# A change to a kernel

A Trainium2 kernel in raw Bass. Each change is traced through the code before it is run; then its result is given, and at the end why.

## The inputs

The reference program's inputs, by name, type and shape:

~~~text
x: float32 [64, 64, 128]
ctx_1024: float32 [64, 64, 128]
L0_attn_w_qkv: float32 [384, 128]
L0_attn_w_out: float32 [128, 128]
L0_xattn_q_w: float32 [128, 128]
L0_xattn_q_b: float32 [128]
L0_xattn_k_w: float32 [128, 128]
L0_xattn_k_b: float32 [128]
L0_xattn_v_w: float32 [128, 128]
L0_xattn_v_b: float32 [128]
L0_xattn_o_w: float32 [128, 128]
L0_xattn_o_b: float32 [128]
L0_ffn_router_w: float32 [128, 8]
L0_ffn_w1: float32 [8, 128, 128]
L0_ffn_w2: float32 [8, 128, 128]
L0_ffn_shared_gate_up: float32 [128, 256]
L0_ffn_shared_down: float32 [128, 128]
L0_ffn_shared_gate_w: float32 [128, 1]
~~~

## The kernel

This version passes the check below. Parts that the changes do not touch are left out, as marked.

~~~python
from contextlib import ExitStack
import numpy as np
import concourse.bass as bass
from concourse import mybir
ALU = mybir.AluOpType
ACT = mybir.ActivationFunctionType
F32 = mybir.dt.float32
F16 = mybir.dt.float16
BF16 = mybir.dt.bfloat16
AX_X = mybir.AxisListType.X
P = 128
D = 128
H, DH, S = 16, 8, 64
TOKENS = 64 * S
TILES = 4
G = TILES * P
NG = TOKENS // G
E = 8
PAIRS = H // 2
# ... lines 20 to 23 left out
W_SCALE = 256.0
# ... lines 25 to 27 left out
W_GATE, W_UP = W_1 + E, W_1 + E + 1
W_2 = W_UP + 1
W_DOWN = W_2 + E
W_OA = W_DOWN + 1
W_OB = W_OA + 4
NW = W_OB + 4
NW16 = W_UP + 1
# ... lines 35 to 43 stand in the diff
        def sb(name, shape, dt=F32):
            return ctx.enter_context(nc.sbuf_tensor(name, shape, dt))
        def sem(name):
            return ctx.enter_context(nc.semaphore(name))
        w = sb("w", [P, NW, D])
# ... lines 49 to 55 stand in the diff
        masks = sb("masks", [P, 4, S], BF16)
        den_ones = sb("den_ones", [P, 8, 32])
# ... lines 58 to 61 left out
        seg = sb("seg", [P, TILES, E])
        xt = sb("xt", [P, G])
        ct = sb("ct", [P, G])
        xn = sb("xn", [P, TILES, D])
        xt16, ct16 = sb("xt16", [P, 2, G], F16), sb("ct16", [P, 2, G], F16)
# ... lines 67 to 71 left out
        v_block = {a: sb("v_block" + a, [P, TILES, PAIRS, 32]) for a in "AB"}
# ... lines 73 to 85 left out
        mean_var = sb("mean_var", [P, TILES, 2])
        rstd = sb("rstd", [P, TILES])
        veps = sb("veps", [P, TILES])
        eps = sb("eps", [P, TILES])
        x1 = sb("x1", [P, TILES, D])
        x1b = sb("x1b", [P, TILES, D])
# ... lines 92 to 94 left out
        x3 = sb("x3", [P, TILES, D])
        logit = sb("logit", [P, TILES, E + 1])
        top = sb("top", [P, TILES, 8])
        small = [sb(f"small{k}", [P, TILES, E]) for k in range(6)]
        col = [sb(f"col{k}", [P, TILES]) for k in range(4)]
        gate = sb("gate", [P, TILES, E + 1])
        act_h = sb("act_h", [P, 2, G])
        sh_h = sb("sh_h", [P, G])
        moe_sum = sb("moe_sum", [P, TILES, D])
        bank = [ctx.enter_context(nc.psum_tensor(f"bank{i}", [P, 512], F32)) for i in range(BANKS)]
        scratch = {a: nc.dram_tensor("split_" + a, [4, P, G], F16).ap() for a in "AB"}
        score_bank, t_bank = bank[0:2], bank[2:4]
        ctx_bank, y_bank, den_bank, side_bank = bank[4], bank[5], bank[6], bank[7]
        expert_bank = bank[4:6]
        def per_attention(name):
# ... lines 110 to 119 stand in the diff
        xt_in, ct_in, xn_in, stored = sem("xt_in"), sem("ct_in"), sem("xn_in"), sem("stored")
        q_written, k_written = per_attention("q_written"), per_attention("k_written")
        v_written, v_placed = per_attention("v_written"), per_attention("v_placed")
# ... lines 123 to 125 left out
        roped_ready, rope_sum_ready = sem("roped_ready"), sem("rope_sum_ready")
# ... lines 127 to 131 left out
        ctx_written, ctx_kept = per_attention("ctx_written"), per_attention("ctx_kept")
# ... lines 133 to 138 left out
        res_ready, rstd_ready, normed = ({a: sem(name + a) for a in norms}
                                         for name in ("res_ready", "rstd_ready", "normed"))
        stats_ready, var_ready = ({a: sem(name + a) for a in norms} for name in ("stats_ready", "var_ready"))
        veps_ready = {a: sem("veps_ready" + a) for a in norms}
        biased = sem("biased")
        logits_written, logit_ready, exp_ready = sem("logits_written"), sem("logit_ready"), sem("exp_ready")
# ... lines 145 to 151 stand in the diff
            step(0, a=True, b=False, c=False, nxt=True)
            step(1, a=True, b=True, c=False, nxt=True)
            with eng.Fori(2, NG - 1) as n:
                step(n, a=True, b=True, c=True, nxt=True)
            step(NG - 1, a=True, b=True, c=True, nxt=False)
            step(NG, a=False, b=True, c=True, nxt=False)
            step(NG + 1, a=False, b=False, c=True, nxt=False)
        @block.sync
        def _(sp):
            sp.dma_start(xt[:], x_t[0]).then_inc(first_in, 16)
            sp.dma_start(w[:, 0:W_QB], weights[:, 0:W_QB]).then_inc(first_in, 16)
            sp.dma_start(ident[:], c_ident).then_inc(first_in, 16)
# ... lines 164 to 170 stand in the diff
                sp.dma_start(xn[:], x[0]).then_inc(xn_in, 16)
            def expert_loads():
                sp.dma_start(rw[:], router).then_inc(experts_in, 16)
                sp.dma_start(w[:, W_1:W_OA], weights[:, W_1:W_OA]).then_inc(experts_in, 16)
            def carry(n):
                if not isinstance(n, int):
                    sp.sem_inc(carried, 1)
            def stack_rows(a, part):
                base, order, rows, done = ((0, (0, 0, 1), q_rows, scores_stacked) if part == "q" else
                                           (2, (0, 1, 0), k_rows, t_stacked))
                for s, hl in enumerate(order):
                    src = scratch[a][base + hl].rearrange("(g r) t -> r g t", g=4)
                    sp.dma_start(rows[a][32 * s:32 * s + 32], src).then_inc(done[a], 16)
            def stack_blocks(a, part):
                base, order, blocks, done = ((0, (0, 0, 1), q_block, t_stacked) if part == "q" else
                                             (2, (0, 1, 0), k_block, scores_stacked))
                for s, hl in enumerate(order):
                    src = scratch[a][base + hl].rearrange("(g r) t -> r g t", g=4)
                    for r in range(4):
                        sp.dma_start(blocks[a][32 * s + 8 * r:32 * s + 8 * r + 8, :, r, :],
                                     src[8 * r:8 * r + 8]).then_inc(done[a], 16)
# ... lines 192 to 199 left out
            def step(n, a, b, c, nxt):
# ... lines 201 to 245 left out
                if nxt:
# ... lines 247 to 250 left out
                    carry(n)
                    sp.dma_start(ct[:], ctx_t[n + 1]).then_inc(ct_in, 16)
                if a:
                    sp.wait_ge(split_ready["B"], 2 * n + 2)
                    carry(n)
                    spill("B", "q")
                    sp.wait_ge(spilled["B"], 32 * n + 32)
# ... lines 258 to 263 stand in the diff
            spill("A", "k")
            sp.wait_ge(zeroed["A"], ZERO_FILLS)
# ... lines 266 to 268 left out
            other_loads()
            stack_rows("A", "k")
# ... lines 271 to 277 stand in the diff
            pool.memset(half_neg[:], -0.5).then_inc(pool_const, 1)
            pool.memset(eps[:], EPS).then_inc(pool_const, 1)
            pool.memset(seg[:], 1.0).then_inc(pool_const, 1)
            pool.wait_ge(pool_const, 3)
            pool.memset(seg[:, :, 0:1], 0.0).then_inc(pool_const, 1)
# ... lines 283 to 289 stand in the diff
                    .then_inc(rope_sum_ready, 1)
                pool.wait_ge(rope_sum_ready, 2 * n + k)
                pool.wait_ge(hi_ready["B"], 2 * n + k)
                pool.tensor_tensor(split[part + "B"][:, 1, :], rope_sum[:], split[part + "B"][:, 0, :],
                                   ALU.subtract).then_inc(split_ready["B"], 1)
            def inverse_root(n, j):
                pool.wait_ge(var_ready[j], 4 * n + 4)
# ... lines 297 to 305 stand in the diff
                if nxt:
                    pool.wait_ge(xt_hi, n + 2)
                    pool.tensor_tensor(xt16[:, 1, :], xt[:], xt16[:, 0, :], ALU.subtract).then_inc(xt_split, 1)
                if a:
                    pool.wait_ge(ct_hi, n + 1)
                    pool.tensor_tensor(ct16[:, 1, :], ct[:], ct16[:, 0, :], ALU.subtract).then_inc(ct_split, 1)
                if not b and not c:
                    pool.wait_ge(loaded, 16 * N_LOADS)
# ... lines 314 to 319 left out
                    pool.wait_ge(res_ready["B"], m + 1)
                if a:
# ... lines 322 to 333 stand in the diff
                pe.matmul(dst, weights16[:, 0, slot, :], moving16[:, 0, :], start=True, stop=False)
                pe.matmul(dst, weights16[:, 0, slot, :], moving16[:, 1, :], start=False, stop=False)
                return pe.matmul(dst, weights16[:, 1, slot, :], moving16[:, 0, :], start=False, stop=True)
            def project(slot, moving):
                return three_products(side_bank[:, :], w16, slot, moving)
            def project_rows(dst, source16, moving16):
                width = moving16[0].shape[-1]
                for t in range(TILES):
# ... lines 342 to 345 left out
                    mm = pe.matmul(out, source16[:, 1, tokens], moving16[0], start=False, stop=True)
# ... lines 347 to 349 left out
            def turn(dst, source):
                for t in range(TILES):
                    mm = pe.transpose(dst[:, t * P:(t + 1) * P], source(t), ident[:])
                return mm
            def half_scores(dst, t, half, a, rows, blocks, mask):
# ... lines 355 to 359 left out
                for gg in range(2):
                    g = 2 * half + gg
                    for b in range(2):
                        lo = t * P + 64 * b
                        mm = pe.matmul(dst[64 * b:64 * b + 64, gg * 256:gg * 256 + 256],
# ... lines 365 to 373 left out
            def turn_maxima(n, a):
                pe.wait_ge(max_ready[a], 8 * n + 8)
                for t in range(TILES):
                    mm = pe.transpose(side_bank[0:H, t * P:(t + 1) * P], neg_max[a][:, t, :], ident[:])
# ... lines 378 to 405 left out
            def spread_sums(n, a, u):
# ... lines 407 to 410 left out
                for k in range(4):
                    for part in (inv_hi, inv_lo):
                        mm = pe.matmul(y_bank[:, k * P:(k + 1) * P], spread[:, 4 * u + k, :], part[:],
                                       start=(part is inv_hi), stop=(part is inv_lo))
                mm.then_inc(spread_written[a], 1)
            def out_project(n, a, slot):
                pe.wait_ge(ctx_s_ready[a], 2 * n + 2)
                for t in range(TILES):
                    for i in range(2):
                        for b in range(2):
                            mm = pe.matmul(y_bank[64 * b:64 * b + 64, t * P:(t + 1) * P],
# ... lines 422 to 424 left out
            def expert(n, e):
                if e < E:
                    pe.wait_ge(silu_ready, (E + 1) * n + e + 1)
                    source = act_h[:, e % 2, :]
                else:
                    pe.wait_ge(sh_ready, n + 1)
                    source = sh_h[:]
                if e == 0:
                    pe.wait_ge(ctx_kept["B"], 2 * n + 2)
                elif e == 1:
                    pe.wait_ge(res_ready["B"], n + 1)
                elif e < 6:
                    pe.wait_ge(expert_added, (E + 1) * n + e - 1)
                elif e < 8:
                    pe.wait_ge(expert_added, (E + 1) * n + e)
                out_bank = expert_bank[e % 2 if e < 7 else e - 7]
                for t in range(TILES):
                    mm = pe.matmul(out_bank[:, t * P:(t + 1) * P], source[:, t * P:(t + 1) * P],
                                   w[:, W_2 + e, :], start=True, stop=True)
                mm.then_inc(expert_written, 1)
            def hidden(n, e):
                if e >= 2:
                    pe.wait_ge(silu_ready, (E + 1) * n + e - 1)
                three_products(t_bank[e % 2][:, :], w16, W_1 + e, x2t16).then_inc(h_written, 1)
            def up(n):
                pe.wait_ge(silu_ready, (E + 1) * n + E)
                three_products(t_bank[1][:, :], w16, W_UP, x2t16).then_inc(up_written, 1)
            def step(n, a, b, c, nxt):
                m, k = n - 1, n - 2
# ... lines 454 to 465 stand in the diff
                        pe.wait_ge(max_ready["A"], 8 * n + 8)
                    scores(m, "B", 0)
                if nxt:
# ... lines 469 to 477 stand in the diff
                    expert(k, 2)
                    hidden(k, 4)
                if nxt:
                    pe.wait_ge(split_ready["A"], 2 * n + 3)
                    project(W_KA, xt16).then_inc(k_written["A"], 1)
# ... lines 483 to 499 left out
                if a:
                    pe.wait_ge(t_stacked["A"], STACK * n + STACK)
                    if c:
                        pe.wait_ge(silu_ready, (E + 1) * k + 6)
# ... lines 504 to 521 left out
                if b:
                    if a:
                        pe.wait_ge(probs_ready["A"], 8 * n + 8)
                    elif c:
                        pe.wait_ge(expert_added, (E + 1) * k + 6)
# ... lines 527 to 532 left out
                if b:
                    t_scores(m, "B", 1)
                    if a:
                        pe.wait_ge(ctx_kept["A"], 2 * n + 2)
                        pe.wait_ge(inv_step["A"], 2 * n + 1)
                    context(m, "B", 0)
# ... lines 539 to 544 stand in the diff
                    context(m, "B", 1)
                if a:
# ... lines 547 to 554 left out
                if a:
                    pe.wait_ge(roped_ready, 4 * n + 2)
                    project_v(W_VB, ct16).then_inc(v_written["B"], 1)
                if c:
                    if b:
# ... lines 560 to 565 stand in the diff
                    spread_sums(m, "B", 0)
                if a:
# ... lines 568 to 576 stand in the diff
                    pe.wait_ge(v_placed["B"], 2 * n + 2)
# ... lines 578 to 584 stand in the diff
                        pe.wait_ge(max_ready["B"], 8 * m + 8)
                    else:
                        pe.wait_ge(max_ready["A"], 8 * n + 8)
                    scores(n + 1, "A", 0)
                if a:
                    pe.wait_ge(roped_ready, 4 * n + 3)
# ... lines 591 to 598 stand in the diff
                    expert(k, 7)
                if nxt:
                    scores(n + 1, "A", 2)
                if c:
                    if b:
                        pe.wait_ge(res_ready["B"], m + 1)
                    expert(k, 8)
                if nxt:
                    pe.wait_ge(roped_ready, 4 * n + 4)
                    project_v(W_VA, xt16).then_inc(v_written["A"], 1)
                if b:
                    pe.wait_ge(normed["B"], m + 1)
# ... lines 611 to 613 left out
                if b:
# ... lines 615 to 617 left out
                    project_rows(den_bank, x2t16, (rw16[:, 0, :], rw16[:, 1, :])).then_inc(logits_written, 1)
                if c:
                    pe.wait_ge(expert_added, (E + 1) * k + E + 1)
# ... lines 621 to 623 left out
            project(W_QA, xt16).then_inc(q_written["A"], 1)
            pe.wait_ge(split_ready["A"], 1)
            project(W_KA, xt16).then_inc(k_written["A"], 1)
            pe.wait_ge(split_ready["A"], 2)
            project_v(W_VA, xt16).then_inc(v_written["A"], 1)
            pe.wait_ge(v_placed["A"], 2)
            pe.wait_ge(zeroed["A"], ZERO_FILLS)
            pe.wait_ge(scores_stacked["A"], STACK)
            for t in range(TILES):
# ... lines 633 to 646 stand in the diff
                for half in range(2):
                    act.wait_ge(t_written[a], 8 * n + 2 * t + half + 1)
                    act.activation(probs[:, t % 2, half * 512:half * 512 + 512], t_bank[half][:, :],
                                   ACT.Exp, scale=SCALE).then_inc(probs_ready[a], 1)
            def keep_context(n, a, u):
                act.wait_ge(ctx_written[a], 2 * n + u + 1)
                act.copy(ctx_raw[a][:, 2 * u:2 * u + 2, :].rearrange("p t c -> p (t c)"), ctx_bank[:, :])\
                   .then_inc(ctx_kept[a], 1)
            def load_table(function):
                act.activation(warm[:], half_neg[:, 0:1], function).then_inc(warm_written, 1)
            def silu(n, e):
                act.wait_ge(h_written, (E + 1) * n + e + 1)
                if e >= 2:
                    act.wait_ge(expert_written, (E + 1) * n + e - 1)
                act.activation(act_h[:, e % 2, :], t_bank[e % 2][:, :], ACT.Silu,
                               scale=1 / W_SCALE).then_inc(silu_ready, 1)
            def step(n, a, b, c, nxt):
                m, k = n - 1, n - 2
                if nxt:
                    act.wait_ge(v_written["A"], n + 1)
                    if not isinstance(n, int):
                        act.sem_inc(carried_act, 1)
# ... lines 669 to 689 stand in the diff
                        act.wait_ge(v_written["B"], n)
                    act.copy(ct16[:, 0, :], ct[:]).then_inc(ct_hi, 1)
                if nxt:
                    act.wait_ge(k_written["A"], n + 2)
                    hi_part("k")
                if c:
                    silu(k, 4)
                    silu(k, 5)
# ... lines 698 to 702 left out
                    exps(n, "A", 0)
                    exps(n, "A", 1)
                    act.wait_ge(probs_used["A"], 4 * n + 1)
                    exps(n, "A", 2)
                    keep_context(n, "A", 0)
                    act.wait_ge(probs_used["A"], 4 * n + 2)
                    exps(n, "A", 3)
# ... lines 710 to 712 left out
                    exps(m, "B", 0)
# ... lines 714 to 718 left out
                    exps(m, "B", 1)
                if b:
                    act.wait_ge(probs_used["B"], 4 * m + 1)
                    exps(m, "B", 2)
                if a:
# ... lines 724 to 726 left out
                    act.copy(split["kB"][:, 0, :], rope_sum[:]).then_inc(hi_ready["B"], 1)
                if b:
                    keep_context(m, "B", 0)
                    act.wait_ge(probs_used["B"], 4 * m + 2)
                    exps(m, "B", 3)
                    if c:
                        load_table(ACT.Silu)
                    keep_context(m, "B", 1)
                if c:
                    silu(k, 6)
                    silu(k, 7)
# ... lines 738 to 755 stand in the diff
            act.wait_ge(first_in, 48)
            weight_hi(W_QA, W_QB)
            act.copy(xt16[:, 0, :], xt[:]).then_inc(xt_hi, 1)
            act.wait_ge(q_written["A"], 1)
# ... lines 760 to 765 stand in the diff
            weight_hi(W_1, NW16)
            act.activation(rw16[:, 0, :], rw[:], ACT.Copy, scale=W_SCALE).then_inc(w_hi_ready, 1)
            steps(step, act)
        @block.vector
        def _(dve):
            def lo_part(part):
                buf = split[part + "A"]
# ... lines 773 to 796 stand in the diff
                    dve.wait_ge(scores_written[a], 8 * n + 2 * t + half + 1)
                    dve.tensor_reduce(
                        neg_max[a][:, t, :].rearrange("p (r g) -> p g r", r=4)[:, 2 * half:2 * half + 2, :],
                        score_bank[half][:, :].rearrange("p (g r k) -> p g r k", g=2, k=S),
                        AX_X, ALU.max, negate=True).then_inc(max_ready[a], 1)
            def inverse_sums(n, a):
                dve.wait_ge(probs_used[a], 4 * n + 4)
                dve.reciprocal(inv_den[:], den_bank[:, 0:P]).then_inc(inv_step[a], 1)
                dve.wait_ge(inv_step[a], 2 * n + 1)
                dve.tensor_tensor(inv_own[:], inv_den[:], own_head[:], ALU.mult).then_inc(inv_step[a], 1)
# ... lines 807 to 809 left out
                dve.tensor_tensor(inv_lo[:], inv_own[:], inv_hi[:], ALU.subtract).then_inc(inv_ready[a], 1)
            def normalise(n, a, u):
                tiles = slice(2 * u, 2 * u + 2)
                dve.wait_ge(ctx_kept[a], 2 * n + u + 1)
                dve.wait_ge(spread_written[a], 2 * n + u + 1)
                dve.tensor_tensor(ctx_n[:, tiles].rearrange("p t i r q -> p (t i r q)"), y_bank[:, :],
                                  ctx_raw[a][:, tiles, :].rearrange("p t c -> p (t c)"),
                                  ALU.mult).then_inc(ctx_n_ready[a], 1)
                dve.wait_ge(ctx_n_ready[a], 2 * n + u + 1)
                dve.tensor_tensor(ctx_s[:, tiles], ctx_n[:, tiles, :, 0, :], ctx_n[:, tiles, :, 1, :],
                                  ALU.add).then_inc(ctx_s_ready[a], 1)
            def statistics(n, j, source):
                for t in range(TILES):
                    dve.bn_stats(stats[:, t, :], source[:, t, :]).then_inc(stats_ready[j], 1)
                dve.wait_ge(stats_ready[j], 4 * n + 4)
                if not isinstance(n, int):
                    dve.sem_inc(carried, 1)
                for t in range(TILES):
                    dve.bn_aggr(mean_var[:, t, :], stats[:, t, :]).then_inc(var_ready[j], 1)
            def normed_rows(n, j, source, dst):
                dve.wait_ge(rstd_ready[j], n + 1)
                for t in range(TILES):
                    ins = dve.tensor_scalar(dst[:, t, :], source[:, t, :], mean_var[:, t, 0:1],
                                            rstd[:, t:t + 1], ALU.subtract, ALU.mult)
                ins.then_inc(normed[j], 1)
            def add_residual(n, j, residual):
                dve.wait_ge(y_written[j], n + 1)
                dve.tensor_tensor(res[:].rearrange("p t d -> p (t d)"), y_bank[:, :],
                                  residual[:].rearrange("p t d -> p (t d)"), ALU.add)\
                   .then_inc(res_ready[j], 1)
                dve.wait_ge(res_ready[j], n + 1)
# ... lines 841 to 880 stand in the diff
                dve.wait_ge(up_written, n + 1)
                dve.scalar_tensor_tensor(out=sh_h[:], in0=t_bank[1][:, :], scalar=1 / W_SCALE,
                                         in1=act_h[:, E % 2, :], op0=ALU.mult, op1=ALU.mult)\
                   .then_inc(sh_ready, 1)
            def add_expert(n, e):
                if e > 0:
                    dve.wait_ge(expert_added, (E + 1) * n + e)
                dve.wait_ge(expert_written, (E + 1) * n + e + 1)
                before = x2 if e == 0 else moe_sum
                for t in range(TILES):
                    ins = dve.scalar_tensor_tensor(
                        out=moe_sum[:, t, :], in0=expert_bank[e % 2 if e < 7 else e - 7][:, t * P:(t + 1) * P],
                        scalar=gate[:, t, e:e + 1], in1=before[:, t, :], op0=ALU.mult, op1=ALU.add)
                ins.then_inc(expert_added, 1)
            def step(n, a, b, c, nxt):
# ... lines 896 to 933 left out
                if a:
                    normed_rows(n, "A", res, x1)
                if b:
# ... lines 937 to 957 stand in the diff
                    shared_hidden(k)
                if b:
                    dve.wait_ge(biased, m + 1)
                    add_residual(m, "B", x1b)
                if c:
                    add_expert(k, 7)
                if b:
                    normed_rows(m, "B", res, x2)
                if nxt:
# ... lines 967 to 986 stand in the diff
                                         in1=w16[:, 0, first:last, :], op0=ALU.mult, op1=ALU.subtract)\
                   .then_inc(w_split, 1)
            def turned_lo(n, a, source, dst):
                dve.wait_ge(x_hi[a], n + 1)
                dve.tensor_tensor(dst[:, 1, :], source[:, :], dst[:, 0, :], ALU.subtract)\
                   .then_inc(xt_ready[a], 1)
            def zero_fills(a):
                dve.memset(q_rows[a][96:128], 0.0).then_inc(zeroed[a], 1)
                dve.memset(k_rows[a][96:128], 1.0).then_inc(zeroed[a], 1)
                dve.memset(v_block[a][:], 0.0).then_inc(zeroed[a], 1)
            dve.memset(k_block["A"][:], 0.0).then_inc(zeroed["A"], 1)
# ... lines 998 to 1000 left out
            lo_part("q")
# ... lines 1002 to 1010 stand in the diff
            for t in range(TILES):
# ... lines 1012 to 1017 stand in the diff
            dve.wait_ge(w_hi_ready, 4)
            weight_lo(W_1, NW16)
            dve.scalar_tensor_tensor(out=rw16[:, 1, :], in0=rw[:], scalar=W_SCALE, in1=rw16[:, 0, :],
                                     op0=ALU.mult, op1=ALU.subtract).then_inc(w_split, 1)
            steps(step, dve)
def constants():
    half = DH // 2
    freq = 1.0 / 10000.0 ** (np.arange(half, dtype=np.float32) / half)
    angle = np.arange(S, dtype=np.float32)[None, :] * np.float32(freq)[:, None]
    cos, sin = np.cos(angle).astype(np.float32), np.sin(angle).astype(np.float32)
    rope = np.concatenate([np.tile(np.concatenate([cos, cos]), (H, 1)),
                           np.tile(np.concatenate([-sin, sin]), (H, 1))], axis=1)
    rope = rope / np.float32(W_SCALE)
    masks = np.zeros((P, 4, S), np.float32)
# ... lines 1032 to 1034 left out
    den_ones = np.zeros((P, TILES, 2, 2, TILES, 2, 2), np.float32)
# ... lines 1036 to 1046 left out
    return dict(rope=rope, c_ident=np.eye(P, dtype=np.float32),
                c_masks=masks.astype(mybir.dt.np(BF16)), c_den_ones=den_ones.reshape(P, 8, 32),
                c_spread=spread.reshape(P, 8, P), c_own_head=own_head.reshape(P, P))
def kernel(**inputs):
# ... lines 1051 to 1057 left out
    def out_slices(m):
# ... lines 1059 to 1062 left out
        return slots.reshape(4, P, D)
    q_w, k_w, v_w = a["L0_xattn_q_w"], a["L0_xattn_k_w"], a["L0_xattn_v_w"]
    gate_up = a["L0_ffn_shared_gate_up"]
    slots = [a["L0_attn_w_qkv"][i * D:(i + 1) * D].T for i in range(3)]
    slots += [q_w.T, swap_halves(q_w).T, k_w.T, swap_halves(k_w).T, v_w.T]
    slots += [*a["L0_ffn_w1"], gate_up[:, :D], gate_up[:, D:], *a["L0_ffn_w2"], a["L0_ffn_shared_down"]]
# ... lines 1069 to 1081 stand in the diff
           for k, v in arrays.items()}
    out = nc.dram_tensor("out", (NG, P, TILES, D), F32, kind="ExternalOutput").ap()
    decoder_layer(nc, out=out, **aps)
    result = run_bass_kernel_spmd(nc, [{"in_" + k: v for k, v in arrays.items()}], core_ids=[0])
    got = result.results[0]["out"]
    return np.ascontiguousarray(got.transpose(0, 2, 1, 3)).reshape(S, S, D)
~~~

## The check

Each version is built for the chip and then run in the instruction-level simulator with its race detector on. The run must end, and the outputs must be finite and agree with the reference within bounds. A version can fail by a data race, a semaphore race, a deadlock, NaN or inf, wrong values, a read of memory that it has not written, or a refusal by the build. The simulator fills memory that was never written with NaN and refuses most reads of bytes that still belong to an earlier tile.

## Change 1, to the kernel above

~~~diff
--- before.py
+++ after.py
@@ -35,9 +35,9 @@
 ROUTER = 16
 ROWS, BLOCKS = 16 * 3, 16 * 12
 STACK = ROWS + BLOCKS
-N_LOADS = 8
+N_LOADS = 9
 ZERO_FILLS = 5
-def decoder_layer(nc, x, x_t, ctx_t, weights, router, row_consts, biases, c_ident, c_masks,
+def decoder_layer(nc, x, x_t, ctx_t, weights, router, row_consts, v_biases, biases, c_ident, c_masks,
                   c_den_ones, c_spread, c_own_head, out):
     ctx = ExitStack()
     with ctx:
@@ -49,7 +49,9 @@
         w16 = sb("w16", [P, 2, NW16, D], F16)
         rw = sb("rw", [P, E + 1])
         rw16 = sb("rw16", [P, 2, E + 1], F16)
-        rows3 = sb("rows3", [P, 3, D])
+        rows3 = sb("rows3", [P, 2, D])
+        v_bias = sb("v_bias", [P, 2, P])
+        out_bias = sb("out_bias", [P, 1, D])
         bias = sb("bias", [P, 4])
         bias_s = sb("bias_s", [P, 4])
         ident = sb("ident", [P, P])
@@ -110,10 +112,11 @@
             return {a: sem(name + a) for a in "AB"}
         loaded, pool_const = sem("weights_loaded"), sem("pool_const")
         zeroed = per_attention("zeroed")
-        carried, carried_act = sem("waits_carried"), sem("waits_carried_act")
+        carried, carried_act, carried_pool = (sem("waits_carried" + e) for e in ("", "_act", "_pool"))
         warm_written = sem("warm_written")
         w_hi_ready, w_split = sem("w_hi_ready"), sem("w_split")
-        bias_scaled = sem("bias_scaled")
+        bias_scaled, v_bias_projected, out_bias_ready = (sem("bias_scaled"), sem("v_bias_projected"),
+                                                         sem("out_bias_ready"))
         xt_hi, xt_split, ct_hi, ct_split = sem("xt_hi"), sem("xt_split"), sem("ct_hi"), sem("ct_split")
         x_hi = per_attention("x_hi")
         first_in, experts_in = sem("first_in"), sem("experts_in")
@@ -145,7 +148,6 @@
         router_step, gates_ready = sem("router_step"), sem("gates_ready")
         h_written, silu_ready = sem("h_written"), sem("silu_ready")
         up_written, sh_ready = sem("up_written"), sem("sh_ready")
-        x3_free = sem("x3_free")
         expert_written, expert_added = sem("expert_written"), sem("expert_added")
         block = ctx.enter_context(nc.Block())
         def steps(step, eng):
@@ -164,7 +166,7 @@
             def other_loads():
                 sp.dma_start(w[:, W_QB:W_1], weights[:, W_QB:W_1]).then_inc(loaded, 16)
                 sp.dma_start(w[:, W_OA:NW], weights[:, W_OA:NW]).then_inc(loaded, 16)
-                for dst, src in ((rows3, row_consts), (bias, biases), (masks, c_masks), (den_ones, c_den_ones),
+                for dst, src in ((rows3, row_consts), (v_bias, v_biases), (bias, biases), (masks, c_masks), (den_ones, c_den_ones),
                                  (spread, c_spread), (own_head, c_own_head)):
                     sp.dma_start(dst[:], src).then_inc(loaded, 16)
                 sp.dma_start(ct[:], ctx_t[0]).then_inc(ct_in, 16)
@@ -258,6 +260,10 @@
                     carry(n)
                     stack_rows("B", "q")
                     stack_blocks("B", "q")
+                if c:
+                    sp.wait_ge(normed["C"], n - 1)
+                    carry(n)
+                    sp.dma_start(out[n - 2], x3[:]).then_inc(stored, 16)
             sp.wait_ge(split_ready["A"], 1)
             spill("A", "q")
             sp.wait_ge(split_ready["A"], 2)
@@ -271,7 +277,9 @@
             stack_blocks("A", "q")
             expert_loads()
             sp.wait_ge(zeroed["B"], ZERO_FILLS)
+            sp.sem_inc(stored, 16)
             steps(step, sp)
+            sp.wait_ge(stored, 16 * NG + 16)
         @block.gpsimd
         def _(pool):
             pool.memset(q_block["A"][:], 0.0).then_inc(zeroed["A"], 1)
@@ -283,7 +291,6 @@
             pool.wait_ge(xt_hi, 1)
             pool.tensor_tensor(xt16[:, 1, :], xt[:], xt16[:, 0, :], ALU.subtract).then_inc(xt_split, 1)
             pool.memset(q_block["B"][:], 0.0).then_inc(zeroed["B"], 1)
-            pool.sem_inc(x3_free, 1)
             def rope_sum_and_lo(n, part, k):
                 pool.wait_ge(roped_ready, 4 * n + 2 * k)
                 pool.tensor_tensor(rope_sum[:], roped[:, 0, :], roped[:, 1, :], ALU.add)\
@@ -297,9 +304,18 @@
                 pool.tensor_tensor(veps[:], mean_var[:, :, 1], eps[:], ALU.add).then_inc(veps_ready[j], 1)
                 pool.wait_ge(veps_ready[j], n + 1)
                 pool.tensor_tensor(rstd[:], veps[:], half_neg[:], ALU.pow).then_inc(rstd_ready[j], 1)
+            def normed_group(n):
+                pool.wait_ge(rstd_ready["C"], n + 1)
+                if not isinstance(n, int):
+                    pool.sem_inc(carried_pool, 1)
+                for t in range(TILES):
+                    ins = pool.tensor_scalar(x3[:, t, :], moe_sum[:, t, :], mean_var[:, t, 0:1],
+                                             rstd[:, t:t + 1], ALU.subtract, ALU.mult)
+                ins.then_inc(normed["C"], 1)
             def bias_residual(n):
+                pool.wait_ge(out_bias_ready, 1)
                 pool.wait_ge(normed["A"], n + 1)
-                pool.tensor_tensor(x1b[:], x1[:], rows3[:, 1:2, :].to_broadcast([P, TILES, D]), ALU.add)\
+                pool.tensor_tensor(x1b[:], x1[:], out_bias[:].to_broadcast([P, TILES, D]), ALU.add)\
                     .then_inc(biased, 1)
             def step(n, a, b, c, nxt):
                 m, k = n - 1, n - 2
@@ -322,12 +338,11 @@
                     bias_residual(n)
                 if c:
                     inverse_root(k, "C")
-                    pool.wait_ge(normed["C"], k + 1)
-                    pool.dma_start(out[k], x3[:]).then_inc(stored, 16)
                     pool.wait_ge(stored, 16 * k + 16)
-                    pool.sem_inc(x3_free, 1)
+                    if not isinstance(n, int):
+                        pool.sem_inc(carried_pool, 1)
+                    normed_group(k)
             steps(step, pool)
-            pool.wait_ge(stored, 16 * NG)
         @block.tensor
         def _(pe):
             def three_products(dst, weights16, slot, moving16):
@@ -454,12 +469,14 @@
                 if c:
                     hidden(k, 0)
                     hidden(k, 1)
+                if c:
+                    expert(k, 0)
+                    hidden(k, 2)
+                    expert(k, 1)
+                    hidden(k, 3)
                 if a and b:
                     pe.wait_ge(v_placed["A"], 2 * n + 2)
                     turn_maxima(n, "A")
-                if c:
-                    expert(k, 0)
-                    hidden(k, 2)
                 if b:
                     pe.wait_ge(scores_stacked["B"], STACK * m + STACK)
                     if a:
@@ -469,9 +486,6 @@
                     pe.wait_ge(xt_split, n + 2)
                     pe.wait_ge(max_t_ready["A"], n + 1)
                     project(W_QA, xt16).then_inc(q_written["A"], 1)
-                if c:
-                    expert(k, 1)
-                    hidden(k, 3)
                 if b:
                     scores(m, "B", 1)
                 if c:
@@ -539,6 +553,8 @@
                 if a:
                     if c:
                         pe.wait_ge(expert_added, (E + 1) * k + 6)
+                    if not b:
+                        pe.wait_ge(out_bias_ready, 1)
                     spread_sums(n, "A", 0)
                 if b:
                     t_scores(m, "B", 2)
@@ -560,6 +576,9 @@
                         pe.wait_ge(probs_ready["B"], 8 * m + 8)
                     hidden(k, 6)
                     hidden(k, 7)
+                    if b:
+                        pe.wait_ge(ctx_kept["B"], 2 * m + 2)
+                    expert(k, 6)
                 if b:
                     if a:
                         pe.wait_ge(res_ready["A"], n + 1)
@@ -568,9 +587,7 @@
                     pe.wait_ge(normed["A"], n + 1)
                     turn(den_bank, lambda t: x1[:, t, :]).then_inc(x_turned["A"], 1)
                 if c:
-                    if b:
-                        pe.wait_ge(ctx_kept["B"], 2 * m + 2)
-                    expert(k, 6)
+                    hidden(k, 8)
                 if b:
                     spread_sums(m, "B", 1)
                 if a:
@@ -578,7 +595,7 @@
                     pe.wait_ge(xt_ready["A"], n + 1)
                     project(W_QB, x1t16).then_inc(q_written["B"], 1)
                 if c:
-                    hidden(k, 8)
+                    up(k)
                 if nxt:
                     pe.wait_ge(scores_stacked["A"], STACK * n + 2 * STACK)
                     if b:
@@ -591,8 +608,6 @@
                     project(W_QBR, x1t16).then_inc(q_written["B"], 1)
                 if nxt:
                     scores(n + 1, "A", 1)
-                if c:
-                    up(k)
                 if b:
                     out_project(m, "B", W_OB)
                 if c:
@@ -633,14 +648,24 @@
                 scores(0, "A", t)
             turn_maxima(0, "A")
             pe.wait_ge(zeroed["B"], ZERO_FILLS)
+            pe.wait_ge(loaded, 16 * N_LOADS)
+            for i in range(2):
+                mm = pe.matmul(y_bank[:, 0:D], v_bias[:, i, :], w[:, W_OB + 2 * i, :],
+                               start=(i == 0), stop=(i == 1))
+            mm.then_inc(v_bias_projected, 1)
             pe.wait_ge(w_split, 2)
-            pe.wait_ge(loaded, 16 * N_LOADS)
             steps(step, pe)
         @block.scalar
         def _(act):
             def hi_part(part):
                 act.activation(split[part + "A"][:, 0, :], side_bank[:, :], ACT.Copy, scale=1 / W_SCALE)\
                    .then_inc(hi_ready["A"], 1)
+            def place_v(a):
+                for b in range(2):
+                    act.activation(v_block[a][64 * b:64 * b + 64, :, :, 16 * b:16 * b + 16],
+                                   side_bank[64 * b:64 * b + 64, :].rearrange("p (t c d) -> p t c d",
+                                                                              t=TILES, d=16),
+                                   ACT.Copy, scale=1 / W_SCALE).then_inc(v_placed[a], 1)
             def maxima(a):
                 act.copy(neg_max_t[a][:], side_bank[0:H, :]).then_inc(max_t_ready[a], 1)
             def exps(n, a, t):
@@ -669,21 +694,20 @@
                     act.dma_start(xt[:], x_t[n + 1]).then_inc(xt_in, 16)
                 if c:
                     silu(k, 0)
+                    silu(k, 1)
+                if nxt:
+                    act.wait_ge(xt_in, 16 * n + 16)
+                    act.copy(xt16[:, 0, :], xt[:]).then_inc(xt_hi, 1)
+                if c:
+                    silu(k, 2)
+                    silu(k, 3)
                 if a:
                     act.wait_ge(max_turned["A"], n + 1)
                     maxima("A")
-                if nxt:
-                    act.wait_ge(xt_in, 16 * n + 16)
-                    act.copy(xt16[:, 0, :], xt[:]).then_inc(xt_hi, 1)
-                if c:
-                    silu(k, 1)
                 if nxt:
                     act.wait_ge(spilled["A"], 32 * n + 32)
                     act.wait_ge(q_written["A"], n + 2)
                     hi_part("q")
-                if c:
-                    silu(k, 2)
-                    silu(k, 3)
                 if a:
                     act.wait_ge(ct_in, 16 * n + 16)
                     if b:
@@ -738,18 +762,26 @@
                 if a:
                     act.wait_ge(x_turned["A"], n + 1)
                     act.copy(x1t16[:, 0, :], den_bank[:, :]).then_inc(x_hi["A"], 1)
+                    act.wait_ge(v_written["B"], n + 1)
+                    place_v("B")
                 if c:
                     silu(k, 8)
                 if a:
                     act.wait_ge(rope_sum_ready, 2 * n + 2)
                     act.copy(split["qB"][:, 0, :], rope_sum[:]).then_inc(hi_ready["B"], 1)
                 if b:
+                    load_table(ACT.Exp)
                     act.wait_ge(x_turned["B"], m + 1)
                     act.copy(x2t16[:, 0, :], t_bank[0][:, :]).then_inc(x_hi["B"], 1)
+                if nxt:
+                    act.wait_ge(v_written["A"], n + 2)
+                    place_v("A")
+                if b:
                     act.wait_ge(logit_ready, m + 1)
                     act.activation(small[0][:], small[1][:], ACT.Exp).then_inc(exp_ready, 1)
                     act.activation(col[0][:].unsqueeze(2), logit[:, :, E:E + 1], ACT.Exp, scale=-1.0)\
                        .then_inc(exp_ready, 1)
+                    load_table(ACT.Silu)
             def weight_hi(first, last):
                 act.activation(w16[:, 0, first:last, :], w[:, first:last, :], ACT.Copy, scale=W_SCALE)\
                    .then_inc(w_hi_ready, 1)
@@ -760,6 +792,9 @@
             hi_part("q")
             act.wait_ge(k_written["A"], 1)
             hi_part("k")
+            act.wait_ge(zeroed["A"], ZERO_FILLS)
+            act.wait_ge(v_written["A"], 1)
+            place_v("A")
             act.wait_ge(loaded, 16 * N_LOADS)
             weight_hi(W_QB, W_1)
             act.wait_ge(experts_in, 32)
@@ -773,24 +808,12 @@
                 dve.scalar_tensor_tensor(out=buf[:, 1, :], in0=side_bank[:, :], scalar=1 / W_SCALE,
                                          in1=buf[:, 0, :], op0=ALU.mult, op1=ALU.subtract)\
                    .then_inc(split_ready["A"], 1)
-            def place_v(a):
-                for b in range(2):
-                    dst = v_block[a][64 * b:64 * b + 64, :, :, 16 * b:16 * b + 16]
-                    src = side_bank[64 * b:64 * b + 64, :].rearrange("p (t c d) -> p t c d", t=TILES, d=16)
-                    if a == "A":
-                        dve.tensor_scalar(dst, src, 1 / W_SCALE, None, ALU.mult).then_inc(v_placed[a], 1)
-                    else:
-                        bv = rows3[64 * b:64 * b + 64, 0, :].rearrange("p (c d) -> p c d", d=16)
-                        for t in range(TILES):
-                            ins = dve.scalar_tensor_tensor(out=dst[:, t], in0=src[:, t], scalar=1 / W_SCALE,
-                                                           in1=bv, op0=ALU.mult, op1=ALU.add)
-                        ins.then_inc(v_placed[a], 1)
             def rotate(s, col_b):
                 dve.scalar_tensor_tensor(
                     out=roped[:, s, :].rearrange("p (b s) -> p b s", s=S),
                     in0=side_bank[:, :].rearrange("p (b s) -> p b s", s=S),
                     scalar=bias_s[:, col_b:col_b + 1],
-                    in1=rows3[:, 2:3, S * s:S * s + S].to_broadcast([P, G // S, S]),
+                    in1=rows3[:, 1:2, S * s:S * s + S].to_broadcast([P, G // S, S]),
                     op0=ALU.add, op1=ALU.mult).then_inc(roped_ready, 1)
             def maxima(n, a, t):
                 for half in range(2):
@@ -841,40 +864,43 @@
                 statistics(n, j, res)
             def bc(a):
                 return a.to_broadcast([P, TILES, E])
-            def router_gates(n):
-                done = [0]
-                def chain(ins):
-                    done[0] += 1
-                    ins.then_inc(router_step, 1)
-                    dve.wait_ge(router_step, ROUTER * n + done[0])
+            done = [0]
+            def chain(n, ins):
+                done[0] += 1
+                ins.then_inc(router_step, 1)
+                dve.wait_ge(router_step, ROUTER * n + done[0])
+            def router_logits(n):
+                done[0] = 0
                 dve.wait_ge(logits_written, n + 1)
-                chain(dve.tensor_scalar(logit[:].rearrange("p t e -> p (t e)"),
-                                        den_bank[:, 0:TILES * (E + 1)], 1 / W_SCALE, None, ALU.mult))
+                chain(n, dve.tensor_scalar(logit[:].rearrange("p t e -> p (t e)"),
+                                           den_bank[:, 0:TILES * (E + 1)], 1 / W_SCALE, None, ALU.mult))
                 if not isinstance(n, int):
                     dve.sem_inc(carried, 1)
                 for t in range(TILES):
                     last = dve.max(top[:, t, :], logit[:, t, 0:E])
-                chain(last)
+                chain(n, last)
+                lg, first = logit[:, :, 0:E], top[:, :, 0:1]
+                dve.tensor_tensor(small[1][:], lg, bc(first), ALU.subtract).then_inc(logit_ready, 1)
+            def router_gates(n):
                 lg, first, second = logit[:, :, 0:E], top[:, :, 0:1], top[:, :, 1:2]
-                dve.tensor_tensor(small[1][:], lg, bc(first), ALU.subtract).then_inc(logit_ready, 1)
-                chain(dve.tensor_tensor(small[2][:], lg, bc(second), ALU.is_gt))
-                chain(dve.tensor_tensor(small[3][:], lg, bc(second), ALU.is_equal))
-                chain(dve.tensor_tensor_scan(small[4][:].rearrange("p t e -> p (t e)"),
-                                             seg[:].rearrange("p t e -> p (t e)"),
-                                             small[3][:].rearrange("p t e -> p (t e)"), 0.0,
-                                             ALU.mult, ALU.add))
-                chain(dve.tensor_tensor(col[1][:].unsqueeze(2), first, second, ALU.is_gt))
-                chain(dve.tensor_scalar(col[1][:], col[1][:], -1.0, 2.0, ALU.mult, ALU.add))
-                chain(dve.tensor_tensor(small[4][:], small[4][:], bc(col[1][:].unsqueeze(2)), ALU.is_le))
-                chain(dve.tensor_tensor(small[4][:], small[4][:], small[3][:], ALU.mult))
-                chain(dve.tensor_tensor(small[4][:], small[4][:], small[2][:], ALU.add))
+                chain(n, dve.tensor_tensor(small[2][:], lg, bc(second), ALU.is_gt))
+                chain(n, dve.tensor_tensor(small[3][:], lg, bc(second), ALU.is_equal))
+                chain(n, dve.tensor_tensor_scan(small[4][:].rearrange("p t e -> p (t e)"),
+                                                seg[:].rearrange("p t e -> p (t e)"),
+                                                small[3][:].rearrange("p t e -> p (t e)"), 0.0,
+                                                ALU.mult, ALU.add))
+                chain(n, dve.tensor_tensor(col[1][:].unsqueeze(2), first, second, ALU.is_gt))
+                chain(n, dve.tensor_scalar(col[1][:], col[1][:], -1.0, 2.0, ALU.mult, ALU.add))
+                chain(n, dve.tensor_tensor(small[4][:], small[4][:], bc(col[1][:].unsqueeze(2)), ALU.is_le))
+                chain(n, dve.tensor_tensor(small[4][:], small[4][:], small[3][:], ALU.mult))
+                chain(n, dve.tensor_tensor(small[4][:], small[4][:], small[2][:], ALU.add))
                 dve.wait_ge(exp_ready, 2 * n + 2)
-                chain(dve.tensor_reduce(col[2][:], small[0][:], AX_X, ALU.add))
-                chain(dve.reciprocal(col[2][:], col[2][:]))
-                chain(dve.tensor_tensor(small[4][:], small[4][:], small[0][:], ALU.mult))
-                chain(dve.tensor_tensor(gate[:, :, 0:E], small[4][:], bc(col[2][:].unsqueeze(2)), ALU.mult))
-                chain(dve.tensor_scalar(col[3][:], col[0][:], 1.0, None, ALU.add))
-                chain(dve.reciprocal(gate[:, :, E:E + 1], col[3][:].unsqueeze(2)))
+                chain(n, dve.tensor_reduce(col[2][:], small[0][:], AX_X, ALU.add))
+                chain(n, dve.reciprocal(col[2][:], col[2][:]))
+                chain(n, dve.tensor_tensor(small[4][:], small[4][:], small[0][:], ALU.mult))
+                chain(n, dve.tensor_tensor(gate[:, :, 0:E], small[4][:], bc(col[2][:].unsqueeze(2)), ALU.mult))
+                chain(n, dve.tensor_scalar(col[3][:], col[0][:], 1.0, None, ALU.add))
+                chain(n, dve.reciprocal(gate[:, :, E:E + 1], col[3][:].unsqueeze(2)))
                 assert done[0] == ROUTER
             def shared_hidden(n):
                 dve.wait_ge(silu_ready, (E + 1) * n + E + 1)
@@ -937,21 +963,19 @@
                     normalise(m, "B", 0)
                 if a:
                     turned_lo(n, "A", den_bank, x1t16)
-                    dve.wait_ge(v_written["B"], n + 1)
-                    place_v("B")
                 if b:
                     normalise(m, "B", 1)
                 if a:
                     dve.wait_ge(rope_sum_ready, 2 * n + 1)
                     dve.wait_ge(q_written["B"], 2 * n + 1)
                     rotate(0, 0)
-                if c:
-                    add_expert(k, 6)
                 if nxt:
                     maxima(n + 1, "A", 0)
                 if a:
                     dve.wait_ge(q_written["B"], 2 * n + 2)
                     rotate(1, 1)
+                if c:
+                    add_expert(k, 6)
                 if nxt:
                     maxima(n + 1, "A", 1)
                 if c:
@@ -967,20 +991,17 @@
                     maxima(n + 1, "A", 2)
                 if b:
                     turned_lo(m, "B", t_bank[0], x2t16)
+                    router_logits(m)
                 if c:
                     add_expert(k, 8)
-                if nxt:
-                    dve.wait_ge(v_written["A"], n + 2)
-                    place_v("A")
+                if c:
+                    dve.wait_ge(expert_added, (E + 1) * k + E + 1)
+                    statistics(k, "C", moe_sum)
+                if b:
+                    router_gates(m)
+                if nxt:
                     maxima(n + 1, "A", 3)
-                if b:
-                    router_gates(m)
-                if c:
-                    dve.wait_ge(expert_added, (E + 1) * k + E + 1)
-                    dve.wait_ge(x3_free, k + 1)
-                    statistics(k, "C", moe_sum)
-                if c:
-                    normed_rows(k, "C", moe_sum, x3)
+                if c:
                     dve.wait_ge(normed["C"], k + 1)
             def weight_lo(first, last):
                 dve.scalar_tensor_tensor(out=w16[:, 1, first:last, :], in0=w[:, first:last, :], scalar=W_SCALE,
@@ -1002,9 +1023,6 @@
             dve.wait_ge(hi_ready["A"], 2)
             lo_part("k")
             zero_fills("A")
-            dve.wait_ge(zeroed["A"], ZERO_FILLS)
-            dve.wait_ge(v_written["A"], 1)
-            place_v("A")
             dve.memset(k_block["B"][:], 0.0).then_inc(zeroed["B"], 1)
             zero_fills("B")
             dve.wait_ge(pool_const, 4)
@@ -1012,6 +1030,9 @@
                 maxima(0, "A", t)
             dve.wait_ge(loaded, 16 * N_LOADS)
             dve.tensor_scalar(bias_s[:], bias[:], W_SCALE, None, ALU.mult).then_inc(bias_scaled, 1)
+            dve.wait_ge(v_bias_projected, 1)
+            dve.tensor_tensor(out_bias[:, 0, :], y_bank[:, 0:D], rows3[:, 0, :], ALU.add)\
+               .then_inc(out_bias_ready, 1)
             dve.wait_ge(bias_scaled, 1)
             dve.wait_ge(w_hi_ready, 2)
             weight_lo(W_QB, W_1)
@@ -1069,13 +1090,14 @@
     slots += [*out_slices(a["L0_attn_w_out"]), *out_slices(a["L0_xattn_o_w"])]
     consts = constants()
     q_b, k_b = a["L0_xattn_q_b"].reshape(D, 1), a["L0_xattn_k_b"].reshape(D, 1)
-    row_consts = np.stack([np.broadcast_to(a["L0_xattn_v_b"], (P, D)), np.broadcast_to(a["L0_xattn_o_b"], (P, D)),
-                           consts.pop("rope")], axis=1)
+    row_consts = np.stack([np.broadcast_to(a["L0_xattn_o_b"], (P, D)), consts.pop("rope")], axis=1)
+    v_b = np.zeros((4, 2, 2, DH, 2, P), np.float32)
+    v_b[:, 0] = a["L0_xattn_v_b"].reshape(2, 4, 2, DH).transpose(1, 2, 3, 0)[..., None]
     arrays = dict(
         x=np.ascontiguousarray(x.transpose(0, 2, 1, 3)), x_t=group_t(a["x"]), ctx_t=group_t(a["ctx_1024"]),
         weights=np.ascontiguousarray(np.stack(slots, axis=1)),
         router=np.concatenate([a["L0_ffn_router_w"], a["L0_ffn_shared_gate_w"]], axis=1),
-        row_consts=row_consts,
+        row_consts=row_consts, v_biases=v_b.reshape(P, 2, P),
         biases=np.concatenate([q_b, swap_halves(q_b), k_b, swap_halves(k_b)], axis=1), **consts)
     nc = bacc.Bacc("TRN2", target_bir_lowering=False, num_devices=1)
     aps = {k: nc.dram_tensor("in_" + k, v.shape, mybir.dt.from_np(v.dtype), kind="ExternalInput").ap()
~~~

### Trace

1. Inventory, in diff order.
- `N_LOADS` 8→9; new argument `v_biases`.
- `rows3` shrinks to `[P, 2, D]`; new `v_bias`, `out_bias`.
- New semaphores `carried_pool`, `v_bias_projected`, `out_bias_ready`; `x3_free` goes.
- SP stores `x3`, starts with `sem_inc(stored, 16)` and ends with a wait for `16 * NG + 16`.
- Pool gains `normed_group` and reads `out_bias` in `bias_residual`.
- PE moves experts 0, 1, 6, hidden 2, 3, 8 and `up`, and adds a bias product in `y_bank` (bank 5).
- ACT takes `place_v`, reorders silu and `maxima`, adds table loads.
- DVE loses `place_v` and the C normalisation, splits the router in two, moves `add_expert(k, 6)` and `maxima(n + 1, "A", 3)`.
- Host packs `v_b` and a two-row `row_consts`.

2. Loads and shapes. Two weight DMAs plus `rows3, v_bias, bias, masks, den_ones, spread, own_head` make 9, so 144 is the full count. `rows3` row 0 is o_b and row 1 is rope, and `rotate` now reads `1:2`. Growth is 1024 + 512 − 512 = 1024 bytes per partition; the total cannot be formed.

3. Is the bias algebra right? `v_b` has 4·2·2·8 = 128 rows, then 2, then P. `v_b[:, 0]` is (4,2,8,2,P), and `reshape(2,4,2,DH).transpose(1,2,3,0)` is (4,2,8,2) before the broadcast axis. Partition 32g+8h+d of slice i holds head 8i+2g+h. That agrees with `v_block` pairs of 32 columns, 16 per block b. The filled half is b=0, matched with slot `W_OB + 2 * i`. Each head's probabilities are normalised to sum 1, so v_b passes through to the output projection as a constant row. Both operands are unscaled fp32. The body of `out_slices` is left out, so the slot order is supported only by this consistency.

4. Bias bank. PE waits `loaded` 144, then multiplies into `y_bank[:, 0:D]` with start on i=0 and stop on i=1. DVE waits `v_bias_projected`, then reads. Could step 0 overwrite the bank first? `if not b: pe.wait_ge(out_bias_ready, 1)` stands before `spread_sums(0, "A", 0)`, the first printed writer. Pool waits `out_bias_ready` before its read. DVE reaches the sum after `maxima(0, "A", t)`, which `turn_maxima(0)` needs, and before `weight_lo`, which PE awaits afterwards. No cycle.

5. `x3` handover. First trip n=2, k=0: Pool waits `stored >= 16`, met by the SP increment; `normed["C"]` becomes 1; SP waits n−1=1 and stores out[0], giving 32. At k=1 Pool waits 32. The last store, k=NG−1, brings 16·NG+16. Only one store is ever in flight, so no partial counts mix. The Trainium skill's DMA page says a DMA semaphore must be 0 at its first DMA use; here it is 16. The counting is exact and ordered: `sem_inc` precedes the first store in SP's stream, and that store also depends on Pool's later increment. Whether a tool objects to the nonzero start is not shown, so this remains a residual risk.

6. `moe_sum`, `mean_var` and `rstd` are now read by Pool. DVE runs `router_gates(m)` and `maxima` meanwhile; neither writes these buffers. It then waits `normed["C"] >= k + 1` before the next step. Within Pool, `rstd_ready["C"]` is awaited before the use. All operands are in SBUF, so GpSimd's lack of PSUM access does not matter.

7. `place_v` on ACT. Prelude A: `zeroed["A"]` reaches 5 (Pool's q_block, DVE's k_block, three fills), then `v_written["A"] >= 1`. For B, ACT has no direct `zeroed["B"]` wait. PE waits `zeroed["B"]` before the steps and only later produces `v_written["B"]`, so ACT's wait carries the order. Old readers of `v_block`: `keep_context(m, "B", 1)` waits for the final context earlier on ACT; for A, `v_written["A"]` comes from a later matmul, and matmuls complete in program order. `side_bank`: PE waits `v_placed["B"] >= 2n+2` before W_QB. For A at step 1 it waits 4, met by 2 in the prelude and 2 in step 0. Step 0's first reuse waits `max_t_ready["A"] >= 1`.

8. Early experts, a middle trip. PE: hidden 0, 1, expert 0, hidden 2, expert 1, hidden 3, turn. ACT: silu 0, 1, xt copy, silu 2, 3, maxima. Silu 2 needs `expert_written` 1; silu 3 needs 2; both come before `turn_maxima`. Hidden 2 needs silu 0 and hidden 3 needs silu 1. Banks 4 and 5 last held experts 7 and 8; PE's end-of-step wait for `(E + 1) * k + E + 1` frees them.

9. Late experts. Expert 6 into bank 4 waits silu count 7, adds of experts 0 to 5, and `ctx_kept["B"] >= 2m+2`. Is the last B context issued before it? `spread_sums(m, "B", 0)` needs all contexts, and the region from hidden 6 to it is printed without one, so the context is earlier. Expert 7 also uses bank 4 and waits for 7 adds. DVE's `add_expert(k, 6)` follows `rotate(1, 1)`, whose W_QBR product PE issues before expert 7. Hidden 8 needs silu 6; `up` needs silu 7. Silu 8 needs seven experts written and comes after `place_v("B")`, whose inputs PE already issued. `turn` into `t_bank[0]` waits `normed["B"]`, behind `shared_hidden`.

10. Router. `router_logits` resets `done` and chains 2; gates chain 8 + 6 = 14, total 16. DVE increments `logit_ready` before gates waits `exp_ready`. ACT waits `v_written["A"] >= n+2` first; PE issues that projection before the B turn, so no cycle forms. `gate` is overwritten after the wait for all nine adds. `den_bank` is read before `maxima(n + 1, "A", 3)`, and the next PE step waits for `max_ready["A"] >= 8(n+1)+8`. The exact line of scores 3 is left out; its input, maxima 2, precedes the router in either visible gap.

11. Drain steps. At n=NG+1 only c runs: expert 6 skips the B wait, and SP waits `normed["C"] >= NG`, which Pool supplies.

12. Weighing. No fault is established. The riskiest new access is ACT's write of `v_block["B"]` after DVE's memset, closed by PE's `pe.wait_ge(zeroed["B"], ZERO_FILLS)` before it produces `v_written["B"]`. What remains is the nonzero start of `stored` and the unseen packing. The forecast is a pass.

Verdict before the run: it passes the check (chance of passing: 80 in 100).

### Result

The version passed the check.

## Why change 1 passed

A near version deadlocked:

~~~text
DeadlockException: Deadlock detected!
simulate(): machine quiescent with 8 timeline(s) still parked — deadlock:
  Core 0: ACT waits for PE, PE waits for ACT.
  The program has branches, so an instruction said to be still to come may never run.
  Core 0: ACT is stuck at I-3329 (TensorCopy, kernel.py:670): max_turnedA (Sem149) is 2 and must be >= 3. PE I-1566 (Matmult, kernel.py:392) would add 1, but comes 13 instructions after I-1543, where PE is stuck; 1 more instruction would add to it.
[cut]
~~~

From that version to this one:

~~~diff
--- before.py
+++ after.py
@@ -695,19 +695,18 @@
                 if c:
                     silu(k, 0)
+                    silu(k, 1)
+                if nxt:
+                    act.wait_ge(xt_in, 16 * n + 16)
+                    act.copy(xt16[:, 0, :], xt[:]).then_inc(xt_hi, 1)
+                if c:
+                    silu(k, 2)
+                    silu(k, 3)
                 if a:
                     act.wait_ge(max_turned["A"], n + 1)
                     maxima("A")
-                if nxt:
-                    act.wait_ge(xt_in, 16 * n + 16)
-                    act.copy(xt16[:, 0, :], xt[:]).then_inc(xt_hi, 1)
-                if c:
-                    silu(k, 1)
                 if nxt:
                     act.wait_ge(spilled["A"], 32 * n + 32)
                     act.wait_ge(q_written["A"], n + 2)
                     hi_part("q")
-                if c:
-                    silu(k, 2)
-                    silu(k, 3)
                 if a:
                     act.wait_ge(ct_in, 16 * n + 16)
~~~

The easiest place to break was the early-expert section, where PE and ACT feed each other. PE now issues `expert(k, 0)`, `hidden(k, 2)`, `expert(k, 1)`, `hidden(k, 3)` and only then `turn_maxima(n, "A")`. `expert(k, 1)` waits for `silu_ready` at `(E + 1) * k + 2`, so `silu(k, 1)` must come before anything on ACT that needs the turn.

In this version ACT runs silu 0, 1, 2 and 3 before `act.wait_ge(max_turned["A"], n + 1)`. Silu 2 needs one expert written and silu 3 needs two. PE supplies both before the turn, so the waits form no cycle.

The near version kept `maxima("A")` between silu 0 and silu 1. Its message shows ACT with `max_turnedA` at 2, needing 3. That is n=2, the first step with c, after one turn in the prelude and one in step 1. PE I-1566, which would add 1, stands behind I-1543, where PE is stuck. That is likely `expert(k, 1)` waiting for silu 1; the shown text does not name PE's semaphore.

The deciding rule comes from the code and the message: each engine's stream passes its waits in order, so neither wait can be met. The differing lines move silu 1, 2 and 3 ahead of `maxima("A")`.

The trace in hindsight. The forecast was right. Step 8 decided it: it sets out both engine orders and puts all four silus before maxima. It says hidden 3 needs silu 1, but omits that `expert(k, 1)` needs it first, and it does not ask what `maxima` placed earlier would do. It also leaves n=2 aside, where banks 4 and 5 are protected by `ctx_kept["B"]` and `res_ready["B"]`. Step 12 ranked `v_block["B"]` as the riskiest access instead.

Steps 3, 4 and 10 lean on left-out lines. The pass settles the head packing for the check, and shows that the check accepts `stored` starting at 16. What a chip does with that nonzero start is not run.

To carry over. When expert work on one engine moves ahead of a step another engine waits for, list every wait the moved calls carry, and confirm for each one that nothing it depends on, on any engine, stands behind a wait for that step, starting at the first trip where all branches run.
